# A change to a kernel

A Trainium2 kernel in Tile for eight cores. Each change is traced through the code before it is run; then its result is given, and at the end why.

## The inputs

From the reference program:

~~~python
kernel_name = 'mk_vit_tower_postln_d1_tok_img768_r4_ef3a3f'
~~~

The reference program's inputs, by name, type and shape, before any split over the cores:

~~~text
x: bfloat16 [32, 3, 64, 64]
L0_tok_W: bfloat16 [192, 768]
L0_tok_b: bfloat16 [192]
L0_attn_in_proj_w: bfloat16 [4, 768, 192]
L0_attn_conv_w: bfloat16 [4, 384, 4]
L0_attn_conv_b: bfloat16 [4, 384]
L0_attn_x_proj_w: bfloat16 [4, 44, 384]
L0_attn_dt_proj_w: bfloat16 [4, 384, 12]
L0_attn_dt_proj_b: bfloat16 [4, 384]
L0_attn_A_log: bfloat16 [4, 384, 16]
L0_attn_D_param: bfloat16 [4, 384]
L0_attn_out_proj_w: bfloat16 [4, 192, 384]
L0_attn_ln_g: bfloat16 [4, 192]
L0_attn_ln_b: bfloat16 [4, 192]
L0_ffn_Wr: bfloat16 [8, 192]
L0_ffn_Wi: bfloat16 [8, 768, 192]
L0_ffn_bi: bfloat16 [8, 768]
L0_ffn_Wo: bfloat16 [8, 192, 768]
L0_ffn_bo: bfloat16 [8, 192]
~~~

## The kernel

This version passes the check below. Lines that stand in the diff are not repeated here, as marked.

~~~python
import concourse.bass as bass
import concourse.tile as tile
from concourse import mybir
BF = mybir.dt.bfloat16
F32 = mybir.dt.float32
ACT = mybir.ActivationFunctionType
ALU = mybir.AluOpType
PSUM = bass.MemoryType.PSUM
L = 4
DM = 192
DI = 384
NST = 16
R = 12
NTOK = 64
NH = 2
TT = NTOK // NH
NS = TT // 16
GROUPS = [list(range(8))]
def input_shard_spec():
    ax = ("core_a", "core_b", "hbm")
    return {
        "x": (ax, None, None, None),
        "L0_ffn_Wi": (ax, None, None),
        "L0_ffn_bi": (ax, None),
        "L0_ffn_Wo": (ax, None, None),
    }
def kernel(tc, ins, outs):
    nc = tc.nc
    V, S, G, T = nc.vector, nc.scalar, nc.gpsimd, nc.tensor
    act = S.activation
    ins = {k: v[tuple(slice(None) for _ in v.shape)] for k, v in ins.items()}
    outs = [o[tuple(slice(None) for _ in o.shape)] for o in outs]
# ... lines 33 to 39 stand in the diff
        outw = const.tile([96, 2, DI], BF, name="outw")
# ... lines 41 to 54 stand in the diff
        bo = const.tile([8, DM], BF, name="bo")
# ... lines 56 to 101 stand in the diff
        V.memset(eps[:], 1e-5)
        xpad, dA, dblS = [], [], []
        for h in range(NH):
            xp_ = const.tile([128, 3, NS, 19], BF, name=f"xpad{h}")
            V.memset(xp_[:], 0.0)
            xpad.append(xp_)
            da_ = const.tile([128, 3, NST, NS, 16], F32, name=f"dA{h}")
            G.memset(da_[:, :, :, :, 0], 0.0)
            dA.append(da_)
# ... lines 111 to 134 stand in the diff
            psB = mctx.enter_context(tc.tile_pool(name="psB", bufs=2, space=PSUM))
            xacc, pm_, py_ = [], [], []
            for h in range(NH):
                t = psX.tile([128, 512], F32, name=f"xacc{h}")
                T.matmul(t[:], lhsT=zrow[:, 0:128], rhs=zrow[:], start=True, stop=True, skip_group_check=True)
                xacc.append(t)
                pm_.append(psX.tile([128, 512], F32, name=f"pm{h}"))
                py_.append(psX.tile([128, 512], F32, name=f"py{h}"))
# ... lines 143 to 376 stand in the diff
                mv = work.tile([NTOK, 3], F32, name="mv", tag="mv")
                V.bn_stats(st[:], src)
                V.bn_aggr(mv[:, 0:2], st[:])
                act(mv[:, 2:3], mv[:, 1:2], ACT.Ln, bias=eps[0:NTOK])
                act(mv[:, 2:3], mv[:, 2:3], ACT.Exp, scale=-0.5)
                V.tensor_scalar(out=dst, in0=src, scalar1=mv[:, 0:1], scalar2=mv[:, 2:3], op0=ALU.subtract, op1=ALU.mult)
            layernorm(h_sb[:], tacc)
        with ExitStack() as fctx:
            psM = fctx.enter_context(tc.tile_pool(name="psM", bufs=3, space=PSUM))
            psN = fctx.enter_context(tc.tile_pool(name="psN", bufs=1, space=PSUM))
            psQ = fctx.enter_context(tc.tile_pool(name="psQ", bufs=2, space=PSUM))
            pt = psQ.tile([96, 2, NTOK], F32, name="Q", tag="Q")
            for c in range(2):
                T.transpose(pt[:, c, :], h_sb[:, c * 96:(c + 1) * 96], identf[0:NTOK, 0:NTOK])
            hsend = const.tile([97, 2, NTOK], BF, name="hsend")
            V.memset(hsend[96:97], 1.0)
            hTf = const.tile([96, 2, NTOK], F32, name="hTf")
            V.tensor_copy(hsend[0:96], pt[:])
            S.copy(hTf[:], pt[:])
            hall = const.tile([97, 8, 2, NTOK], BF, name="hall")
            with tc.collective(replica_groups=GROUPS, shared_outs=[hall[:]], sems=1) as cc:
                (recv,) = cc.sems
                inc = cc.remote_dma_broadcast_einops(hall[:], hsend[:], remote_sem=recv, repeat="R p c t -> S p R c t")
                cc.wait_inc(recv, inc, acquire=[hall[:]])
            pl = psQ.tile([NTOK, 8], F32, name="Q", tag="Q")
            for c in range(2):
                T.matmul(pl[:], lhsT=hTf[:, c, :], rhs=wrT[:, c, :], start=c == 0, stop=c == 1)
            lg = const.tile([NTOK, 8], F32, name="lg")
            mx = const.tile([NTOK, 8], F32, name="mx")
            sm2 = const.tile([NTOK, 4], F32, name="sm2")
            ex = const.tile([NTOK, 8], F32, name="ex")
            wgt = const.tile([NTOK, 8], BF, name="wgt")
            V.tensor_copy(lg[:], pl[:])
            V.max(mx[:], lg[:])
            V.tensor_scalar(out=sm2[:, 0:1], in0=mx[:, 0:1], scalar1=-1.0, scalar2=None, op0=ALU.mult)
            act(ex[:], lg[:], ACT.Exp, bias=sm2[:, 0:1])
            act(sm2[:, 1:2], mx[:, 1:2], ACT.Exp, bias=sm2[:, 0:1])
            act(sm2[:, 2:3], sm2[:, 1:2], ACT.Ln, bias=1.0)
            act(sm2[:, 3:4], sm2[:, 2:3], ACT.Exp, scale=-1.0)
            V.scalar_tensor_tensor(out=ex[:], in0=lg[:], scalar=mx[:, 1:2], in1=ex[:], op0=ALU.is_ge, op1=ALU.mult)
            V.tensor_scalar(out=wgt[:], in0=ex[:], scalar1=sm2[:, 3:4], scalar2=None, op0=ALU.mult)
            pw = psQ.tile([8, NTOK], BF, name="Q", tag="Q")
            T.transpose(pw[:], wgt[:], ident[0:NTOK, 0:NTOK])
            wT = const.tile([8, NTOK], BF, name="wT")
            V.tensor_copy(wT[:], pw[:])
            pwb = psQ.tile([96, 8, NTOK], F32, name="Q", tag="Q")
            for e in range(8):
                T.matmul(pwb[:, e, :], lhsT=ident[0:8, e:e + 1].to_broadcast([8, 96]), rhs=wT[:], start=True, stop=True)
            wb = const.tile([96, 8, NTOK], BF, name="wb")
            V.tensor_copy(wb[:], pwb[:])
            S.preload_act_table_set("gelu_and_others")
            ff = const.tile([128, 6, 512], BF, name="ff")
            pn = psN.tile([96, 2, 512], F32, name="N", tag="N")
            for f in range(6):
                pm = psM.tile([128, 512], F32, name="M", tag="M")
                for c in range(2):
                    kk = 97 if c == 0 else 96
                    T.matmul(pm[:].rearrange("p (r t) -> p r t", r=8), lhsT=wiT[0:kk, c, f * 128:(f + 1) * 128], rhs=hall[0:kk, :, c, :], start=c == 0, stop=c == 1)
                act(ff[:, f, :], pm[:], ACT.Gelu)
            for f in range(6):
                for o in range(2):
                    T.matmul(pn[:, o, :], lhsT=woT[:, f, o * 96:(o + 1) * 96], rhs=ff[:, f, :], start=f == 0, stop=f == 5)
            S.preload_act_table_set("natural_log_exp_and_others")
            part = const.tile([96, 2, 512], BF, name="part")
            V.tensor_copy(part[:, 0, :], pn[:, 0, :])
            S.copy(part[:, 1, :], pn[:, 1, :])
            got = const.tile([96, 8, 2, NTOK], BF, name="got")
            with tc.collective(replica_groups=GROUPS, shared_outs=[got[:]], sems=1) as cc:
                (recv,) = cc.sems
                inc = cc.remote_dma_broadcast_einops(got[:], part[:], remote_sem=recv, rearrange="R p c (S t) -> S p R c t")
                cc.wait_inc(recv, inc, acquire=[got[:]])
            prod = const.tile([96, 8, 2, NTOK], BF, name="prod")
            V.tensor_tensor(out=prod[:], in0=got[:], in1=wb[:].unsqueeze(2).to_broadcast([96, 8, 2, NTOK]), op=ALU.mult)
            pf = psQ.tile([NTOK, DM], F32, name="Q", tag="Q")
            T.matmul(pf[:], lhsT=wT[:], rhs=bo[:], start=True, stop=False, skip_group_check=True)
            for r in range(8):
                for c in range(2):
                    T.matmul(pf[:, c * 96:(c + 1) * 96], lhsT=prod[:, r, c, :], rhs=ident[0:96, 0:96], start=False, stop=r == 7, skip_group_check=True)
            v = const.tile([NTOK, DM], F32, name="v")
            V.tensor_tensor(out=v[:], in0=pf[:], in1=h_sb[:], op=ALU.add)
            res = const.tile([NTOK, DM], BF, name="res")
            layernorm(res[:], v[:])
            every = const.tile([NTOK, 8, DM], BF, name="every")
            with tc.collective(replica_groups=GROUPS, shared_outs=[every[:]], sems=1) as cc:
                (recv,) = cc.sems
                inc = cc.remote_dma_broadcast_einops(every[:], res[:], remote_sem=recv, repeat="R p f -> S p R f")
                cc.wait_inc(recv, inc, acquire=[every[:]])
            nc.sync.dma_start(out=outs[0].rearrange("(r b) t f -> (b t) r f", r=8), in_=every[:])
~~~

## The check

Each version is built for the chip and then run in the instruction-level simulator with its race detector on. The run must end, and the outputs must be finite and agree with the reference within bounds. A version can fail by a data race, a semaphore race, a deadlock, NaN or inf, wrong values, a read of memory that it has not written, or a refusal by the build. The simulator fills memory that was never written with NaN and refuses most reads of bytes that still belong to an earlier tile. Tile gives a tile its slot at its first write; tiles of one tag take their slots in the order in which the code first writes them, while other ready work may be reordered; a deadlock over slots is found when the kernel is built. The race detector takes semaphore waits and drains, with what follows from them, as order. Queue order serves between TensorE's matmuls and transposes, except in the row-tile case below; on another engine it does not order a compute instruction's write after an earlier compute instruction's read, whatever the distance. It also counts as data races, when nothing orders them, two engines on one PSUM bank and 32-partition quadrant, reads included; two matmuls from different row tiles of one tiling mode into one bank and quadrant; and two Pool instructions in which different Q7 cores both read or both write the same 16 partitions, the cores being counted from each operand's start partition. A wait on an engine's compute instruction covers its earlier compute instructions. Most reads of SBUF or PSUM bytes last written under another tensor's name are refused, padding included.

## Change 1, to the kernel above

~~~diff
--- before.py
+++ after.py
@@ -33,7 +33,6 @@
     from contextlib import ExitStack
     with ExitStack() as ctx:
         const = ctx.enter_context(tc.tile_pool(name="const", bufs=1))
-        S.preload_act_table_set("natural_log_exp_and_others")
         xr = const.tile([16, 3, 1024], BF, name="xr")
         tokw = const.tile([96, 2, 768], BF, name="tokw")
         inw = const.tile([128, 6, DM], BF, name="inw")
@@ -41,14 +40,14 @@
         convw = const.tile([128, L, 3, 4], BF, name="convw")
         xpw = const.tile([44, L, DI], BF, name="xpw")
         dtw = const.tile([128, L, 3, R], BF, name="dtw")
-        dtwT = const.tile([64, L, 3, 128], BF, name="dtwT")
+        dtb = const.tile([128, L, 3], BF, name="dtb")
         alog = const.tile([128, L, 3, NST], BF, name="alog")
         dpar = const.tile([128, L, 3], BF, name="dpar")
         lng = const.tile([TT, L, DM], BF, name="lng")
         rows = const.tile([1, L * DI + L * DM + DM], BF, name="rows")
         o_cb, o_lb, o_tb = 0, L * DI, L * DI + L * DM
         my_in = const.tile([128, 3, DM], BF, name="my_in")
-        my_out = const.tile([96, DI], BF, name="my_out")
+        my_out = const.tile([96, 2, DI], BF, name="my_out")
         wi = const.tile([128, 6, DM], BF, name="wi")
         wo = const.tile([96, 2, 768], BF, name="wo")
         wr = const.tile([8, DM], BF, name="wr")
@@ -56,46 +55,48 @@
         wiT = const.tile([97, 2, 768], BF, name="wiT")
         def ld(out, in_, q=nc.sync):
             q.dma_start(out=out, in_=in_)
-        for b in range(4):
-            ld(xr[b * 4:(b + 1) * 4], ins["x"][b].rearrange("c (h y) w -> h c (y w)", y=16), (nc.sync, nc.scalar)[b % 2])
+        for c in range(3):
+            for b in range(4):
+                if c == 0:
+                    ld(xr[b * 4:(b + 1) * 4], ins["x"][b].rearrange("c (h y) w -> h c (y w)", y=16), (nc.sync, nc.scalar)[b % 2])
         ld(tokw[:], ins["L0_tok_W"].rearrange("(c p) f -> p c f", p=96))
-        ld(inw[:].rearrange("p (s c) h -> p s c h", s=2), ins["L0_attn_in_proj_w"][0].rearrange("(s p c) h -> p s c h", p=128, s=2))
-        ld(rows[:, o_tb:o_tb + DM], ins["L0_tok_b"].unsqueeze(0), nc.scalar)
-        ld(convw[:], ins["L0_attn_conv_w"].rearrange("l (p c) k -> p l c k", p=128), nc.scalar)
-        ld(outw[:], ins["L0_attn_out_proj_w"][0].rearrange("(c p) i -> p c i", p=96))
-        ld(rows[:, o_cb:o_cb + L * DI], ins["L0_attn_conv_b"].rearrange("l d -> (l d)").unsqueeze(0), nc.scalar)
+        ld(inw[:].rearrange("p (s c) h -> p s c h", s=2), ins["L0_attn_in_proj_w"][0].rearrange("(s p c) h -> p s c h", p=128, s=2), nc.scalar)
+        ld(convw[:], ins["L0_attn_conv_w"].rearrange("l (p c) k -> p l c k", p=128))
+        ld(rows[:, o_tb:o_tb + DM], ins["L0_tok_b"].unsqueeze(0))
         xps = ins["L0_attn_x_proj_w"].rearrange("l e i -> e l i")
-        ld(xpw[0:32], xps[12:44])
-        ld(xpw[32:44], xps[0:12])
+        ld(xpw[0:32], xps[12:44], nc.scalar)
+        ld(xpw[32:44], xps[0:12], nc.scalar)
+        ld(rows[:, o_cb:o_cb + L * DI], ins["L0_attn_conv_b"].rearrange("l d -> (l d)").unsqueeze(0))
         ld(dtw[:], ins["L0_attn_dt_proj_w"].rearrange("l (p c) r -> p l c r", p=128))
-        for l in range(L):
-            ld(dtwT[44:45, l], ins["L0_attn_dt_proj_b"][l].rearrange("(p c) -> c p", p=128).unsqueeze(0), (nc.sync, nc.scalar)[l % 2])
+        ld(dtb[:], ins["L0_attn_dt_proj_b"].rearrange("l (p c) -> p l c", p=128))
+        pid = nc.sync.partition_id()
+        ld(my_in[:], ins["L0_attn_in_proj_w"].rearrange("l (s p c) h -> (l s) p c h", p=128, s=2)[bass.ds(pid, 1)].rearrange("o p c h -> (o p) c h"))
         ld(alog[:], ins["L0_attn_A_log"].rearrange("l (p c) n -> p l c n", p=128))
         ld(dpar[:], ins["L0_attn_D_param"].rearrange("l (p c) -> p l c", p=128))
+        ld(outw[:], ins["L0_attn_out_proj_w"][0].rearrange("(c p) i -> p c i", p=96))
+        lay = nc.sync.snap(pid // 2) if hasattr(nc.sync, "snap") else pid // 2
+        ld(my_out[:], ins["L0_attn_out_proj_w"].rearrange("l (s p) i -> l p s i", p=96)[bass.ds(lay, 1)].rearrange("o p s i -> (o p) s i"))
         ld(rows[:, o_lb:o_lb + L * DM], ins["L0_attn_ln_b"].rearrange("l d -> (l d)").unsqueeze(0))
         ld(lng[:], ins["L0_attn_ln_g"].unsqueeze(0).to_broadcast([TT, L, DM]))
-        pid = nc.sync.partition_id()
-        ld(my_in[:], ins["L0_attn_in_proj_w"].rearrange("l (s p c) h -> (l s) p c h", p=128, s=2)[bass.ds(pid, 1)].rearrange("o p c h -> (o p) c h"))
-        ld(my_out[:], ins["L0_attn_out_proj_w"].rearrange("l (s p) i -> (l s) p i", p=96)[bass.ds(pid, 1)].rearrange("o p i -> (o p) i"))
         ld(wi[:], ins["L0_ffn_Wi"][0].rearrange("(p f) h -> p f h", p=128))
         ld(wo[:], ins["L0_ffn_Wo"][0].rearrange("(c p) f -> p c f", p=96))
         ld(wr[:], ins["L0_ffn_Wr"])
         ld(bo[:], ins["L0_ffn_bo"])
         ld(wiT[96:97, 0, :].rearrange("o (f p) -> o f p", f=6), ins["L0_ffn_bi"].rearrange("o (p f) -> o f p", p=128))
+        EN = mybir.EngineType
+        ctx.enter_context(tc.manual_schedule(engines={EN.PE, EN.Activation, EN.DVE, EN.Pool}))
+        S.preload_act_table_set("natural_log_exp_and_others")
         identf = const.tile([128, 128], F32, name="identf")
         ident = const.tile([128, 128], BF, name="ident")
         G.memset(identf[:], 0.0)
         G.affine_select(out=identf[:], in_=identf[:], compare_op=ALU.not_equal, fill=1.0, base=0,
                         pattern=[[-1, 128]], channel_multiplier=1)
-        V.tensor_copy(ident[:], identf[:])
+        zrow = const.tile([1, 512], BF, name="zrow")
+        V.memset(zrow[:], 0.0)
         ones = const.tile([1, NTOK], BF, name="ones")
         V.memset(ones[:], 1.0)
         twos = const.tile([1, NTOK], BF, name="twos")
         V.memset(twos[:], 2.0)
-        ones96 = const.tile([96, 1], BF, name="ones96")
-        V.memset(ones96[:], 1.0)
-        zrow = const.tile([1, 512], BF, name="zrow")
-        V.memset(zrow[:], 0.0)
         c40 = const.tile([128, 1], F32, name="c40")
         V.memset(c40[:], 40.0)
         eps = const.tile([128, 1], F32, name="eps")
@@ -111,24 +112,34 @@
             db_ = const.tile([64, TT], BF, name=f"dblS{h}")
             V.memset(db_[:], 1.0)
             dblS.append(db_)
+        V.tensor_copy(ident[:], identf[:])
+        sel = const.tile([32, NST], BF, name="sel")
+        V.tensor_tensor(out=sel[:], in0=ident[0:32, 0:16], in1=ident[0:32, 16:32], op=ALU.add)
+        sel2 = const.tile([32, 2, 128], BF, name="sel2")
+        selc = const.tile([32, 2], F32, name="selc")
+        V.reduce_sum(selc[:, 0:1], identf[0:32, 0:16], axis=mybir.AxisListType.X)
+        V.reduce_sum(selc[:, 1:2], identf[0:32, 16:32], axis=mybir.AxisListType.X)
+        V.tensor_copy(sel2[:], selc[:].unsqueeze(2).to_broadcast([32, 2, 128]))
         tokT = const.tile([128, 6, DM], BF, name="tokT")
         pT = const.tile([128, 6, NTOK], BF, name="pT")
         pT2 = const.tile([128, 6, NTOK], BF, name="pT2")
         inwT = const.tile([96, 2, 768], BF, name="inwT")
-        outwR = const.tile([128, 3, DM], BF, name="outwR")
-        outC = const.tile([128, L, 3, DM], BF, name="outC")
-        osum = const.tile([128, L, 3], F32, name="osum")
+        junk = const.tile([128, DM], BF, name="junk")
+        outC = const.tile([128, 3, DM], BF, name="outC")
         xpwT = const.tile([128, L, 3, 44], BF, name="xpwT")
-        diag = const.tile([128, L, 3, 4, 128], BF, name="diag")
-        convwf = const.tile([128, L, 3, 4], F32, name="convwf")
+        dtw13 = const.tile([128, L, 3, R + 1], BF, name="dtw13")
+        dtwT = const.tile([64, L, 3, 128], BF, name="dtwT")
+        diag = const.tile([128, L, 3, 5, 128], BF, name="diag")
+        convwf = const.tile([128, L, 3, 5], F32, name="convwf")
         eA = const.tile([128, L, 3, NST], F32, name="eA")
         woT = const.tile([128, 6, DM], BF, name="woT")
         wrT = const.tile([96, 2, 8], F32, name="wrT")
-        WSH = 2 * DI + 3 * 96 + 4
-        wsh = const.tile([128, WSH], BF, name="wsh")
-        wall = const.tile([128, 8, WSH], BF, name="wall")
-        G.memset(wsh[96:128, :], 0.0)
+        wshi = const.tile([96, 2 * DI], BF, name="wshi")
+        walli = const.tile([96, 8, 2 * DI], BF, name="walli")
+        wsho = const.tile([128, 3, DM], BF, name="wsho")
+        wallo = const.tile([128, 8, 3, DM], BF, name="wallo")
         work = ctx.enter_context(tc.tile_pool(name="work", bufs=2))
+        big = ctx.enter_context(tc.tile_pool(name="big", bufs=1))
         h_sb = const.tile([NTOK, DM], F32, name="h_sb")
         with ExitStack() as mctx:
             psX = mctx.enter_context(tc.tile_pool(name="psX", bufs=1, space=PSUM))
@@ -143,234 +154,305 @@
             TOK0 = 2 * TT
             xr2 = const.tile([16, 3, 4, 256], BF, name="xr2")
             for c in range(3):
-                cp = (V.tensor_copy, V.tensor_copy, S.copy)[c]
-                cp(xr2[:, c].rearrange("p w (y x) -> p w y x", y=16), xr[:, c, :].rearrange("p (y w x) -> p w y x", y=16, w=4))
+                V.tensor_copy(xr2[:, c].rearrange("p w (y x) -> p w y x", y=16), xr[:, c, :].rearrange("p (y w x) -> p w y x", y=16, w=4))
             pp = psB.tile([128, 6, NTOK], BF, name="B", tag="B")
             for c in range(3):
                 for yh in range(2):
                     for wx in range(4):
                         T.transpose(pp[:, c * 2 + yh, wx * 16:(wx + 1) * 16], xr2[:, c, wx, yh * 128:(yh + 1) * 128], ident[0:16, 0:16])
             ppv = pp[:].rearrange("p k (w t) -> p k t w", w=4)
-            V.tensor_copy(pT[:].rearrange("p k (t w) -> p k t w", w=4), ppv)
-            S.mul(pT2[:].rearrange("p k (t w) -> p k t w", w=4), ppv, 2.0)
             for k in range(6):
                 cc, yh = k // 2, k % 2
                 if k % 3 == 0:
-                    tw = psB.tile([128, 3, DM], BF, name="B", tag="B")
+                    tw = psB.tile([128, 3, DM], BF, name="B", tag="B") if k == 0 else py_[1][:, 0:288].bitcast(BF).rearrange("p (k d) -> p k d", k=3)
                 for e in range(2):
                     src = tokw[:, e, :].rearrange("p (y x c) -> p c y x", y=16, x=16)[:, cc, yh * 8:(yh + 1) * 8, :]
                     T.transpose(tw[:, k % 3, e * 96:(e + 1) * 96], src, ident[0:96, 0:96])
-                if k % 3 == 2:
-                    (V.tensor_copy if k == 2 else S.copy)(tokT[:, k - 2:k + 1, :], tw[:])
-            for h in range(NH):
+                if k == 2:
+                    S.copy(tokT[:, 0:3, :], tw[:])
+                    V.tensor_copy(pT[:].rearrange("p k (t w) -> p k t w", w=4), ppv)
+                if k == 5:
+                    V.tensor_copy(tokT[:, 3:6, :], tw)
+            S.mul(pT2[:].rearrange("p k (t w) -> p k t w", w=4), ppv, 2.0)
+            def embed(h):
                 ts_ = slice(h * TT, (h + 1) * TT)
                 for c in range(2):
                     dst = xacc[h][0:96, c * TT:(c + 1) * TT]
                     for k in range(6):
                         T.matmul(dst, lhsT=tokT[:, k, c * 96:(c + 1) * 96], rhs=pT[:, k, ts_], start=False, stop=False, skip_group_check=True)
                     T.matmul(dst, lhsT=rows[:, o_tb + c * 96:o_tb + (c + 1) * 96], rhs=ones[:, 0:TT], start=False, stop=True, skip_group_check=True)
-            for c in range(2):
-                t = psB.tile([96, 768], BF, name="B", tag="B")
-                for e in range(6):
-                    T.transpose(t[:, e * 128:(e + 1) * 128], inw[:, e, c * 96:(c + 1) * 96], ident[:])
-                (S.copy if c else V.tensor_copy)(inwT[:, c, :], t[:])
-            V.tensor_copy(convwf[:], convw[:])
-            for c in range(3):
-                for k in range(4):
-                    V.tensor_scalar(out=diag[:, 0, c, k, :], in0=ident[:], scalar1=convwf[:, 0, c, k:k + 1], scalar2=None, op0=ALU.mult)
-            t = psB.tile([128, L * 3, 44], BF, name="B", tag="B")
-            for l in range(L):
+            def prep_in0():
+                for c in range(2):
+                    t = psB.tile([96, 768], BF, name="B", tag="B")
+                    for e in range(6):
+                        T.transpose(t[:, e * 128:(e + 1) * 128], inw[:, e, c * 96:(c + 1) * 96], ident[:])
+                    if c:
+                        S.copy(inwT[:, c, :], t[:])
+                    else:
+                        V.tensor_copy(inwT[:, c, :], t[:])
+            def prep_conv0():
+                V.tensor_copy(convwf[:, :, :, 0:4], convw[:])
                 for c in range(3):
-                    T.transpose(t[:, l * 3 + c, :], xpw[:, l, :].rearrange("e (p c) -> e c p", c=3)[:, c, :], ident[0:44, 0:44])
-            V.tensor_copy(xpwT[:].rearrange("p l c e -> p (l c) e"), t[:])
-            V.tensor_scalar(out=eA[:], in0=alog[:], scalar1=80.0, scalar2=None, op0=ALU.min)
-            act(eA[:], eA[:], ACT.Exp)
-            for g in range(2):
+                    for k in range(4):
+                        V.tensor_scalar(out=diag[:, 0, c, k, :], in0=ident[:], scalar1=convwf[:, 0, c, k:k + 1], scalar2=None, op0=ALU.mult)
+            def prep_xp():
+                t = psB.tile([128, L * 3, 44], BF, name="B", tag="B")
+                for l in range(L):
+                    for c in range(3):
+                        T.transpose(t[:, l * 3 + c, :], xpw[:, l, :].rearrange("e (p c) -> e c p", c=3)[:, c, :], ident[0:44, 0:44])
+                S.copy(xpwT[:].rearrange("p l c e -> p (l c) e"), t[:])
+            def prep_dt(g):
+                if g == 0:
+                    G.tensor_copy(dtw13[:, :, :, 0:R], dtw[:])
+                    G.tensor_copy(dtw13[:, :, :, R], dtb[:])
                 t = psB.tile([64, 2, 3, 128], BF, name="B", tag="B")
                 for l in range(2):
                     for c in range(3):
-                        T.transpose(t[32:44, l, c, :], dtw[:, g * 2 + l, c, :], ident[:])
-                (S.copy if g else V.tensor_copy)(dtwT[32:44, g * 2:g * 2 + 2], t[32:44])
-            def center(l, src):
-                G.tensor_tensor(out=outC[:, l].rearrange("p c (s o) -> p s c o", s=2)[:, 0], in0=src(0), in1=osum[:, l, :].unsqueeze(2).to_broadcast([128, 3, 96]), op=ALU.subtract)
-                G.tensor_tensor(out=outC[:, l].rearrange("p c (s o) -> p s c o", s=2)[:, 1], in0=src(1), in1=osum[:, l, :].unsqueeze(2).to_broadcast([128, 3, 96]), op=ALU.subtract)
-            def prep_out0():
+                        T.transpose(t[32:45, l, c, :], dtw13[:, g * 2 + l, c, :], ident[:])
+                V.tensor_copy(dtwT[32:45, g * 2:g * 2 + 2], t[32:45])
+            def prep_A():
+                V.tensor_scalar(out=eA[:], in0=alog[:], scalar1=80.0, scalar2=None, op0=ALU.min)
+                act(eA[:], eA[:], ACT.Exp)
+                V.tensor_copy(convwf[:, :, :, 4], dpar[:])
+                for c in range(3):
+                    V.tensor_scalar(out=diag[:, 0, c, 4, :], in0=ident[:], scalar1=convwf[:, 0, c, 4:5], scalar2=None, op0=ALU.mult)
+            def prep_diag(l, c):
+                G.tensor_tensor(out=diag[:, l, c], in0=ident[:].unsqueeze(1).to_broadcast([128, 5, 128]),
+                                in1=convwf[:, l, c, :].unsqueeze(2).to_broadcast([128, 5, 128]), op=ALU.mult)
+            def prep_out(dst, src):
                 t = psB.tile([128, 3, DM], BF, name="B", tag="B")
                 for c in range(3):
                     for o in range(2):
-                        T.transpose(t[:, c, o * 96:(o + 1) * 96], outw[:, o, :].rearrange("e (p c) -> e c p", c=3)[:, c, :], ident[0:96, 0:96])
+                        T.transpose(t[:, c, o * 96:(o + 1) * 96], src[:, o, :].rearrange("e (p c) -> e c p", c=3)[:, c, :], ident[0:96, 0:96])
+                mn = work.tile([128, 3], F32, name="mn", tag="mn")
                 for c in range(3):
-                    act(outwR[:, c, :], t[:, c, :], ACT.Copy, accum_out=osum[:, 0, c:c + 1])
-                G.tensor_scalar(out=osum[:, 0, :], in0=osum[:, 0, :], scalar1=1.0 / DM, scalar2=0.0, op0=ALU.mult, op1=ALU.add)
-                center(0, lambda s: outwR[:, :, s * 96:(s + 1) * 96])
-            def prep_shard():
+                    act(junk[:], t[:, c, :], ACT.Copy, scale=1.0 / DM, accum_out=mn[:, c:c + 1])
+                for c in range(3):
+                    V.tensor_scalar(out=dst[:, c, :], in0=t[:, c, :], scalar1=mn[:, c:c + 1], scalar2=None, op0=ALU.subtract)
+            def prep_in_shard():
                 for c in range(2):
                     t = psB.tile([96, DI], BF, name="B", tag="B")
                     for e in range(3):
                         T.transpose(t[:, e * 128:(e + 1) * 128], my_in[:, e, c * 96:(c + 1) * 96], ident[:])
-                    (S.copy if c else V.tensor_copy)(wsh[0:96, c * DI:(c + 1) * DI], t[:])
-                t = psB.tile([128, 3, 96], BF, name="B", tag="B")
-                for c in range(3):
-                    T.transpose(t[:, c, :], my_out[:].rearrange("e (p c) -> e c p", c=3)[:, c, :], ident[0:96, 0:96])
-                V.tensor_copy(wsh[:, 2 * DI:2 * DI + 288].rearrange("p (c o) -> p c o", c=3), t[:])
-                t = psB.tile([128, 4], F32, name="B", tag="B")
-                T.matmul(t[:, 3:4], lhsT=zrow[:, 0:128], rhs=zrow[:, 0:1], start=True, stop=True)
-                for c in range(3):
-                    T.matmul(t[:, c:c + 1], lhsT=my_out[:].rearrange("e (p c) -> e c p", c=3)[:, c, :], rhs=ones96[:], start=True, stop=True)
-                V.tensor_copy(wsh[:, 2 * DI + 288:], t[:])
-                with tc.collective(replica_groups=GROUPS, shared_outs=[wall[:]], sems=1) as cc:
-                    (recv,) = cc.sems
-                    inc = cc.remote_dma_broadcast_einops(wall[:], wsh[:], remote_sem=recv, repeat="R p f -> S p R f")
-                    cc.wait_inc(recv, inc, acquire=[wall[:]])
-            def prep_layer(l):
-                for c in range(3):
-                    G.tensor_tensor(out=diag[:, l, c], in0=ident[:].unsqueeze(1).to_broadcast([128, 4, 128]),
-                                    in1=convwf[:, l, c, :].unsqueeze(2).to_broadcast([128, 4, 128]), op=ALU.mult)
-                so = 2 * DI + 288
-                G.tensor_tensor(out=osum[:, l, :], in0=wall[:, 2 * l, so:so + 3], in1=wall[:, 2 * l + 1, so:so + 3], op=ALU.add)
-                G.tensor_scalar(out=osum[:, l, :], in0=osum[:, l, :], scalar1=1.0 / DM, scalar2=0.0, op0=ALU.mult, op1=ALU.add)
-                center(l, lambda s: wall[:, 2 * l + s, 2 * DI:so].rearrange("p (c o) -> p c o", c=3))
+                    V.tensor_copy(wshi[:, c * DI:(c + 1) * DI], t[:])
+            cx = ExitStack()
+            ccs = {}
+            def send_in():
+                ccs["cc"] = cc = cx.enter_context(tc.collective(replica_groups=GROUPS, shared_outs=[walli[:], wallo[:]], sems=2))
+                ccs["inc"] = cc.remote_dma_broadcast_einops(walli[:], wshi[:], remote_sem=cc.sems[0], repeat="R p f -> S p R f")
+            def send_out():
+                cc = ccs["cc"]
+                ccs["inco"] = cc.remote_dma_broadcast_einops(wallo[:], wsho[:], remote_sem=cc.sems[1], repeat="R p c f -> S p R c f")
+            def wait_in():
+                ccs["cc"].wait_inc(ccs["cc"].sems[0], ccs["inc"], acquire=[walli[:]])
+            def wait_out():
+                ccs["cc"].wait_inc(ccs["cc"].sems[1], ccs["inco"], acquire=[wallo[:]])
+                cx.close()
             def w_in(l, s, c, e):
                 if l == 0:
                     return inwT[:, c, s * DI + e * 128:s * DI + (e + 1) * 128]
-                return wall[0:96, 2 * l + s, c * DI + e * 128:c * DI + (e + 1) * 128]
+                return walli[0:96, 2 * l + s, c * DI + e * 128:c * DI + (e + 1) * 128]
+            def w_out(l, c):
+                return outC[:, c, :] if l == 0 else wallo[:, 2 * l, c, :]
             def layer(l, h):
                 pm, pyo = pm_[h], py_[h]
                 seq = lambda a: a.rearrange("p e (s t) -> p e s t", s=NS)
-                p_xi = pm[:, 0:3 * TT].rearrange("p (e t) -> p e t", e=3)
-                p_cv = pm[:, 3 * TT:6 * TT].rearrange("p (e t) -> p e t", e=3)
-                p_z = pm[:, 6 * TT:9 * TT].rearrange("p (e t) -> p e t", e=3)
-                p_dt = pm[:, 9 * TT:12 * TT].rearrange("p (e t) -> p e t", e=3)
+                blk = lambda i: pm[:, i * 3 * TT:(i + 1) * 3 * TT].rearrange("p (e t) -> p e t", e=3)
+                p_xi, p_cv, p_z, p_dt = blk(0), blk(1), blk(2), blk(3)
                 p_db = pm[0:44, 12 * TT:13 * TT]
                 p_y = pyo[:, 0:3 * TT].rearrange("p (e t) -> p e t", e=3)
                 p_o = pyo[0:TT, 3 * TT:3 * TT + DM]
-                xT = work.tile([96, 2, TT], BF, name="xT", tag=f"xT{h}")
-                S.copy(xT[:].rearrange("p c t -> p (c t)"), xacc[h][0:96, 0:2 * TT])
-                for e in range(3):
-                    for c in range(2):
-                        T.matmul(p_xi[:, e, :], lhsT=w_in(l, 0, c, e), rhs=xT[:, c, :], start=c == 0, stop=c == 1)
-                S.copy(xpad[h][:, :, :, 3:19], seq(p_xi))
-                for c in range(3):
-                    for k in range(4):
-                        T.matmul(p_cv[:, c, :].rearrange("p (s t) -> p s t", s=NS), lhsT=diag[:, l, c, k, :], rhs=xpad[h][:, c, :, k:k + 16], start=k == 0, stop=False)
-                    T.matmul(p_cv[:, c, :], lhsT=rows[:, o_cb + l * DI:o_cb + (l + 1) * DI].rearrange("o (p c) -> o c p", c=3)[:, c, :], rhs=ones[:, 0:TT], start=False, stop=True)
-                def silu(dst, src, tag):
-                    sg = work.tile([128, 3, TT], F32, name="sg" + tag, tag=f"sg{tag}{h}")
-                    act(sg[:], src, ACT.Relu, bias=c40[:])
-                    act(sg[:], sg[:], ACT.Exp, bias=c40[:], scale=-1.0)
-                    act(sg[:], sg[:], ACT.Ln, bias=1.0)
-                    act(sg[:], sg[:], ACT.Exp, scale=-1.0)
-                    V.tensor_tensor(out=dst, in0=src, in1=sg[:], op=ALU.mult)
-                xc = work.tile([128, 3, TT], BF, name="xc", tag=f"xc{h}")
-                silu(xc[:], p_cv, "x")
-                for c in range(3):
-                    T.matmul(p_db, lhsT=xpwT[:, l, c, :], rhs=xc[:, c, :], start=c == 0, stop=c == 2)
-                S.copy(dblS[h][0:44, :], p_db)
-                for c in range(3):
-                    T.matmul(p_dt[:, c, :], lhsT=dtwT[32:45, l, c, :], rhs=dblS[h][32:45, :], start=True, stop=True)
-                sa = work.tile([128, 3, TT], F32, name="sa", tag=f"sa{h}")
-                act(sa[:], p_dt, ACT.Abs)
-                act(sa[:], sa[:], ACT.Exp, scale=-1.0)
-                sl = work.tile([128, 3, TT], F32, name="sl", tag=f"sl{h}")
-                act(sl[:], sa[:], ACT.Ln, bias=1.0)
-                su = work.tile([128, 3, TT], F32, name="su", tag=f"su{h}")
-                V.tensor_scalar(out=su[:], in0=sa[:], scalar1=1.0, scalar2=1.0, op0=ALU.add, op1=ALU.subtract)
-                sm = work.tile([128, 3, TT], F32, name="sm", tag=f"sm{h}")
-                V.scalar_tensor_tensor(out=sm[:], in0=p_dt, scalar=0.0, in1=sa[:], op0=ALU.max, op1=ALU.add)
-                V.tensor_tensor(out=sl[:], in0=sl[:], in1=su[:], op=ALU.subtract)
-                dt = work.tile([128, 3, TT], F32, name="dt", tag=f"dt{h}")
-                V.scalar_tensor_tensor(out=dt[:], in0=sl[:], scalar=0.0, in1=sm[:], op0=ALU.min, op1=ALU.add)
-                bc = work.tile([128, 2, NST, TT], BF, name="bc", tag=f"bc{h}")
+                W = lambda shape, dt_, nm: (big if nm in ("E", "bc", "dtA", "dBu", "hs") else work).tile(shape, dt_, name=nm, tag=f"{nm}{h}")
+                xT = W([96, 2, TT], BF, "xT")
+                sgx, sgz = W([128, 3, TT], F32, "sgx"), W([128, 3, TT], F32, "sgz")
+                xc, zs, sz, yz, u = (W([128, 3, TT], BF, n) for n in ("xc", "zs", "sz", "yz", "u"))
+                sa, sl, su, sm, sr, dt = (W([128, 3, TT], F32, n) for n in ("sa", "sl", "su", "sm", "sr", "dt"))
+                E = W([32, NST, TT], BF, "E")
+                bc = W([128, 2, NST, TT], BF, "bc")
+                dtA = W([128, 3, NST, NS, 15], F32, "dtA")
+                dBu, hs = W([128, 3, NST, TT], BF, "dBu"), W([128, 3, NST, TT], BF, "hs")
+                sq, ss, zt = W([TT, DM], F32, "sq"), W([TT, 2], F32, "ss"), W([TT, DM], BF, "zt")
+                pb = {}
+                def proj(s, dst):
+                    for e in range(3):
+                        for c in range(2):
+                            T.matmul(dst[:, e, :], lhsT=w_in(l, s, c, e), rhs=xT[:, c, :], start=c == 0, stop=c == 1)
+                def conv():
+                    for c in range(3):
+                        for k in range(4):
+                            T.matmul(seq(p_cv)[:, c], lhsT=diag[:, l, c, k, :], rhs=xpad[h][:, c, :, k:k + 16], start=k == 0, stop=False)
+                        T.matmul(p_cv[:, c, :], lhsT=rows[:, o_cb + l * DI:o_cb + (l + 1) * DI].rearrange("o (p c) -> o c p", c=3)[:, c, :], rhs=ones[:, 0:TT], start=False, stop=True)
+                def xproj():
+                    for c in range(3):
+                        T.matmul(p_db, lhsT=xpwT[:, l, c, :], rhs=xc[:, c, :], start=c == 0, stop=c == 2)
+                def dtproj():
+                    for c in range(3):
+                        T.matmul(p_dt[:, c, :], lhsT=dtwT[32:45, l, c, :], rhs=dblS[h][32:45, :], start=True, stop=True)
                 def expand(j):
-                    pb = psB.tile([128, NST, TT], F32, name="B", tag="B")
-                    for n in range(NST):
-                        T.matmul(pb[:, n, :], lhsT=ident[0:32, j * NST + n:j * NST + n + 1].to_broadcast([32, 128]), rhs=dblS[h][0:32, :], start=True, stop=True)
-                    S.copy(bc[:, j], pb[:])
-                expand(0)
-                dtA = work.tile([128, 3, NST, NS, 15], F32, name="dtA", tag="dtA")
-                dtv = seq(dt[:])
-                u = work.tile([128, 3, TT], BF, name="u", tag=f"u{h}")
-                for c in range(3):
-                    (V if c == 0 else G).tensor_tensor(
-                        out=dtA[:, c], in0=dtv[:, c, :, 1:16].unsqueeze(1).to_broadcast([128, NST, NS, 15]),
+                    pb[j] = psB.tile([128, NST, TT], F32, name="B", tag="B")
+                    T.matmul(pb[j][:], lhsT=sel2[:, j, :], rhs=E[:], start=True, stop=True)
+                def mk_dtA(c, eng):
+                    eng.tensor_tensor(
+                        out=dtA[:, c], in0=seq(dt[:])[:, c, :, 1:16].unsqueeze(1).to_broadcast([128, NST, NS, 15]),
                         in1=eA[:, l, c, :].unsqueeze(2).unsqueeze(3).to_broadcast([128, NST, NS, 15]), op=ALU.mult)
+                def mk_dA(c):
                     act(dA[h][:, c, :, :, 1:16], dtA[:, c], ACT.Exp, scale=-1.0)
-                    if c == 0:
-                        V.tensor_tensor(out=u[:], in0=dt[:], in1=xc[:], op=ALU.mult)
-                expand(1)
-                dBu = work.tile([128, 3, NST, TT], BF, name="dBu", tag=f"dBu{h}")
-                hs = work.tile([128, 3, NST, TT], BF, name="hs", tag=f"hs{h}")
-                xcD = work.tile([128, 3, TT], BF, name="xcD", tag=f"xcD{h}")
-                G.tensor_tensor(out=xcD[:], in0=xc[:], in1=dpar[:, l, :].unsqueeze(2).to_broadcast([128, 3, TT]), op=ALU.mult)
-                T.matmul(p_y, lhsT=ident[:], rhs=xcD[:], start=True, stop=False, skip_group_check=True)
-                for c in range(3):
+                def mk_dBu(c):
                     V.tensor_tensor(out=dBu[:, c], in0=u[:, c].unsqueeze(1).to_broadcast([128, NST, TT]), in1=bc[:, 0], op=ALU.mult)
-                for c in range(3):
+                def scan(c):
                     V.tensor_tensor_scan(out=hs[:, c].rearrange("p n t -> p (n t)"),
                                          data0=dA[h][:, c].rearrange("p n s t -> p (n s t)"),
                                          data1=dBu[:, c].rearrange("p n t -> p (n t)"),
                                          initial=0.0, op0=ALU.mult, op1=ALU.add)
-                    (G if c < 2 else V).tensor_tensor(out=dBu[:, c], in0=hs[:, c], in1=bc[:, 1], op=ALU.mult)
-                    for n in range(NST):
-                        T.matmul(p_y[:, c, :], lhsT=ident[:], rhs=dBu[:, c, n, :], start=False, stop=n == NST - 1, skip_group_check=True)
-                for e in range(3):
-                    for c in range(2):
-                        T.matmul(p_z[:, e, :], lhsT=w_in(l, 1, c, e), rhs=xT[:, c, :], start=c == 0, stop=c == 1)
-                sz = work.tile([128, 3, TT], BF, name="sz", tag=f"sz{h}")
-                silu(sz[:], p_z, "z")
-                yz = work.tile([128, 3, TT], BF, name="yz", tag=f"yz{h}")
-                V.tensor_tensor(out=yz[:], in0=p_y, in1=sz[:], op=ALU.mult)
-                for c in range(3):
-                    T.matmul(p_o, lhsT=yz[:, c, :], rhs=outC[:, l, c, :], start=c == 0, stop=c == 2, skip_group_check=True)
-                sq = work.tile([TT, DM], F32, name="sq", tag=f"sq{h}")
-                ss = work.tile([TT, 2], F32, name="ss", tag=f"ss{h}")
-                act(sq[:], p_o, ACT.Square, accum_out=ss[:, 0:1])
-                act(ss[:, 1:2], ss[:, 0:1], ACT.Ln, bias=eps[0:TT], scale=1.0 / DM)
-                act(ss[:, 1:2], ss[:, 1:2], ACT.Exp, scale=-0.5)
-                zt = work.tile([TT, DM], BF, name="zt", tag=f"zt{h}")
-                V.scalar_tensor_tensor(out=zt[:], in0=p_o, scalar=ss[:, 1:2], in1=lng[:, l, :], op0=ALU.mult, op1=ALU.mult)
-                lb = o_lb + l * DM
-                if l < L - 1:
-                    for c in range(2):
-                        dst = xacc[h][0:96, c * TT:(c + 1) * TT]
-                        T.matmul(dst, lhsT=rows[:, lb + c * 96:lb + (c + 1) * 96], rhs=ones[:, 0:TT], start=False, stop=False, skip_group_check=True)
-                        T.matmul(dst, lhsT=zt[:, c * 96:(c + 1) * 96], rhs=ident[0:TT, 0:TT], start=False, stop=True, skip_group_check=True)
-                dst = xacc[0][h * TT:(h + 1) * TT, TOK0:TOK0 + DM]
-                T.matmul(dst, lhsT=ident[0:TT, 0:TT], rhs=zt[:], start=False, stop=True, skip_group_check=True)
-            def prep_tok():
+                def hC(c, eng):
+                    eng.tensor_tensor(out=dBu[:, c], in0=hs[:, c], in1=bc[:, 1], op=ALU.mult)
+                def skip_D():
+                    for c in range(3):
+                        T.matmul(p_y[:, c, :], lhsT=diag[:, l, c, 4, :], rhs=xc[:, c, :], start=c == 0, stop=False, skip_group_check=True)
+                def ysum(c0, c1, n0, n1):
+                    for n in range(n0, n1):
+                        T.matmul(p_y[:, c0:c1, :], lhsT=ident[:], rhs=dBu[:, c0:c1, n, :], start=False, stop=n == NST - 1, skip_group_check=True)
+                def oproj():
+                    for c in range(3):
+                        T.matmul(p_o, lhsT=yz[:, c, :], rhs=w_out(l, c), start=c == 0, stop=c == 2, skip_group_check=True)
+                def resid():
+                    lb = o_lb + l * DM
+                    if l < L - 1:
+                        for c in range(2):
+                            dst = xacc[h][0:96, c * TT:(c + 1) * TT]
+                            T.matmul(dst, lhsT=zt[:, c * 96:(c + 1) * 96], rhs=ident[0:TT, 0:TT], start=False, stop=True, skip_group_check=True)
+                    dst = xacc[0][h * TT:(h + 1) * TT, TOK0:TOK0 + DM]
+                    T.matmul(dst, lhsT=ident[0:TT, 0:TT], rhs=zt[:], start=False, stop=True, skip_group_check=True)
+                def resid_b():
+                    lb = o_lb + l * DM
+                    if l < L - 1:
+                        for c in range(2):
+                            dst = xacc[h][0:96, c * TT:(c + 1) * TT]
+                            T.matmul(dst, lhsT=rows[:, lb + c * 96:lb + (c + 1) * 96], rhs=ones[:, 0:TT], start=False, stop=False, skip_group_check=True)
+                E40 = 2.3538526683702e17
+                stt = V.scalar_tensor_tensor
+                return [
+                    (0.0, lambda: S.copy(xT[:].rearrange("p c t -> p (c t)"), xacc[h][0:96, 0:2 * TT])),
+                    (0.35, lambda: proj(0, p_xi)),
+                    (0.75, lambda: S.copy(xpad[h][:, :, :, 3:19], seq(p_xi))),
+                    (0.8, lambda: proj(1, p_z)),
+                    (1.1, conv),
+                    (1.15, resid_b),
+                    (2.1, lambda: act(sgx[:], p_cv, ACT.Relu, bias=c40[:])),
+                    (2.4, lambda: act(sgx[:], sgx[:], ACT.Exp, scale=-1.0)),
+                    (2.65, lambda: act(sgx[:], sgx[:], ACT.Ln, bias=1.0, scale=E40)),
+                    (2.95, lambda: act(sgx[:], sgx[:], ACT.Exp, scale=-1.0)),
+                    (3.3, lambda: V.tensor_tensor(out=xc[:], in0=p_cv, in1=sgx[:], op=ALU.mult)),
+                    (3.35, lambda: act(sgz[:], p_z, ACT.Relu, bias=c40[:])),
+                    (3.6, lambda: act(sgz[:], sgz[:], ACT.Exp, scale=-1.0)),
+                    (3.7, xproj),
+                    (4.0, lambda: S.copy(dblS[h][0:44, :], p_db)),
+                    (4.1, lambda: act(sgz[:], sgz[:], ACT.Ln, bias=1.0, scale=E40)),
+                    (4.2, lambda: G.tensor_tensor(out=E[:], in0=dblS[h][0:32, :].unsqueeze(1).to_broadcast([32, NST, TT]), in1=sel[:].unsqueeze(2).to_broadcast([32, NST, TT]), op=ALU.mult)),
+                    (4.3, dtproj),
+                    (4.35, lambda: act(sgz[:], sgz[:], ACT.Exp, scale=-1.0)),
+                    (4.6, lambda: act(sa[:], p_dt, ACT.Abs)),
+                    (4.9, lambda: act(sa[:], sa[:], ACT.Exp, scale=-1.0)),
+                    (5.15, lambda: act(sl[:], sa[:], ACT.Ln, bias=1.0)),
+                    (5.15, lambda: V.tensor_scalar(out=su[:], in0=sa[:], scalar1=1.0, scalar2=1.0, op0=ALU.add, op1=ALU.subtract)),
+                    (5.2, lambda: S.copy(zs[:], p_z)),
+                    (5.3, lambda: stt(out=sm[:], in0=p_dt, scalar=0.0, in1=sa[:], op0=ALU.max, op1=ALU.add)),
+                    (5.35, lambda: G.tensor_tensor(out=sz[:], in0=zs[:], in1=sgz[:], op=ALU.mult)),
+                    (5.4, lambda: expand(0)),
+                    (5.5, lambda: V.tensor_tensor(out=sr[:], in0=sm[:], in1=su[:], op=ALU.subtract)),
+                    (5.7, lambda: V.tensor_tensor(out=dt[:], in0=sl[:], in1=sr[:], op=ALU.add)),
+                    (5.85, lambda: expand(1)),
+                    (5.85, lambda: S.copy(bc[:, 0], pb[0][:])),
+                    (5.9, lambda: mk_dtA(0, V)),
+                    (5.9, lambda: mk_dtA(1, G)),
+                    (6.5, lambda: V.tensor_tensor(out=u[:], in0=dt[:], in1=xc[:], op=ALU.mult)),
+                    (6.5, lambda: mk_dA(0)),
+                    (6.7, lambda: mk_dBu(0)),
+                    (6.85, lambda: mk_dtA(2, G)),
+                    (7.0, lambda: mk_dA(1)),
+                    (7.05, lambda: scan(0)),
+                    (7.45, lambda: S.copy(bc[:, 1], pb[1][:])),
+                    (7.95, lambda: mk_dA(2)),
+                    (8.2, lambda: mk_dBu(1)),
+                    (8.2, lambda: hC(0, G)),
+                    (8.5, lambda: scan(1)),
+                    (9.0, skip_D),
+                    (9.6, lambda: mk_dBu(2)),
+                    (9.65, lambda: hC(1, G)),
+                    (9.95, lambda: scan(2)),
+                    (10.85, lambda: ysum(0, 2, 0, 8)),
+                    (11.1, lambda: hC(2, V)),
+                    (11.3, lambda: ysum(0, 2, 8, 16)),
+                    (11.6, lambda: ysum(2, 3, 0, 8)),
+                    (12.0, lambda: ysum(2, 3, 8, 16)),
+                    (12.4, lambda: V.tensor_tensor(out=yz[:], in0=p_y, in1=sz[:], op=ALU.mult)),
+                    (12.7, oproj),
+                    (13.2, lambda: act(sq[:], p_o, ACT.Square, accum_out=ss[:, 0:1])),
+                    (13.5, lambda: act(ss[:, 1:2], ss[:, 0:1], ACT.Ln, bias=eps[0:TT], scale=1.0 / DM)),
+                    (13.75, lambda: act(ss[:, 1:2], ss[:, 1:2], ACT.Exp, scale=-0.5)),
+                    (14.0, lambda: stt(out=zt[:], in0=p_o, scalar=ss[:, 1:2], in1=lng[:, l, :], op0=ALU.mult, op1=ALU.mult)),
+                    (14.4, resid),
+                ]
+            def prep_tok(part):
                 tok_dst = xacc[0][0:NTOK, TOK0:TOK0 + DM]
-                for k in range(6):
-                    T.matmul(tok_dst, lhsT=pT2[:, k, :], rhs=tokT[:, k, :], start=False, stop=False, skip_group_check=True)
+                if part < 2:
+                    for k in range(part * 3, part * 3 + 3):
+                        T.matmul(tok_dst, lhsT=pT2[:, k, :], rhs=tokT[:, k, :], start=False, stop=False, skip_group_check=True)
+                    return
                 T.matmul(tok_dst, lhsT=twos[:], rhs=rows[:, o_tb:o_tb + DM], start=False, stop=False, skip_group_check=True)
                 for l in range(L):
                     T.matmul(tok_dst, lhsT=ones[:], rhs=rows[:, o_lb + l * DM:o_lb + (l + 1) * DM], start=False, stop=l == L - 1, skip_group_check=True)
-            def prep_ffn():
-                for c in range(2):
-                    t = psB.tile([96, 768], BF, name="B", tag="B")
-                    for f in range(6):
-                        T.transpose(t[:, f * 128:(f + 1) * 128], wi[:, f, c * 96:(c + 1) * 96], ident[:])
-                    S.copy(wiT[0:96, c, :], t[:])
-                for g in range(2):
-                    t = psB.tile([128, 3, DM], BF, name="B", tag="B")
-                    for f in range(3):
-                        for o in range(2):
-                            T.transpose(t[:, f, o * 96:(o + 1) * 96], wo[:, o, :].rearrange("e (p f) -> e f p", f=6)[:, g * 3 + f, :], ident[0:96, 0:96])
-                    S.copy(woT[:, g * 3:g * 3 + 3, :], t[:])
+            def prep_wi(c):
+                t = psB.tile([96, 768], BF, name="B", tag="B")
+                for f in range(6):
+                    T.transpose(t[:, f * 128:(f + 1) * 128], wi[:, f, c * 96:(c + 1) * 96], ident[:])
+                S.copy(wiT[0:96, c, :], t[:])
+            def prep_wo(g):
+                t = psB.tile([128, 3, DM], BF, name="B", tag="B")
+                for f in range(3):
+                    for o in range(2):
+                        T.transpose(t[:, f, o * 96:(o + 1) * 96], wo[:, o, :].rearrange("e (p f) -> e f p", f=6)[:, g * 3 + f, :], ident[0:96, 0:96])
+                S.copy(woT[:, g * 3:g * 3 + 3, :], t[:])
+            def prep_wr():
                 t = psB.tile([96, 2, 8], BF, name="B", tag="B")
                 for c in range(2):
                     T.transpose(t[:, c, :], wr[:, c * 96:(c + 1) * 96], ident[0:8, 0:8])
                 S.copy(wrT[:], t[:])
-            prep_out0()
-            prep_shard()
-            layer(0, 0)
-            prep_tok()
-            layer(0, 1)
+            P = 7.5
+            prog = [
+                (-2.0, lambda: embed(0)),
+                (-1.5, prep_in0),
+                (-1.4, lambda: embed(1)),
+                (-1.0, prep_conv0),
+                (0.9, prep_xp),
+                (1.2, lambda: prep_dt(0)),
+                (3.36, prep_A),
+                (2.2, lambda: prep_dt(1)),
+                (2.5, prep_in_shard),
+                (5.0, send_in),
+                (8.0, lambda: prep_out(outC, outw)),
+                (9.6, lambda: prep_out(wsho, my_out)),
+                (10.5, send_out),
+                (2 * P - 0.1, wait_in),
+                (4 * P + 3.0, wait_out),
+                (2 * P + 2.2, lambda: prep_tok(0)),
+                (3 * P + 2.2, lambda: prep_tok(1)),
+                (4 * P + 2.2, lambda: prep_tok(2)),
+                (4 * P + 2.7, lambda: prep_wi(0)),
+                (5 * P + 2.2, lambda: prep_wi(1)),
+                (5 * P + 2.5, prep_wr),
+                (6 * P + 2.2, lambda: prep_wo(0)),
+                (7 * P + 2.2, lambda: prep_wo(1)),
+            ]
             for l in range(1, L):
-                prep_layer(l)
-                if l == 2:
-                    prep_ffn()
+                for c in range(3):
+                    prog.append((3.9 + l * 0.01, lambda l=l, c=c: prep_diag(l, c)))
+            for l in range(L):
                 for h in range(NH):
-                    layer(l, h)
+                    prog += [((2 * l + h) * P + t, f) for t, f in layer(l, h)]
+            prog.sort(key=lambda e: e[0])
+            for _, f in prog:
+                f()
             tacc = xacc[0][0:NTOK, TOK0:TOK0 + DM]
             def layernorm(dst, src):
                 st = work.tile([NTOK, 6], F32, name="st", tag="st")
~~~

### Trace

1. The diff, in its order.
   - Loads: DMA queues are reshuffled. `dtb` replaces the `dtwT[44:45]` loads. `my_out` grows to `[96, 2, DI]` and is loaded at `lay = pid // 2`.
   - `tc.manual_schedule` covers PE, Activation, DVE and Pool, and the table preload moves below it.
   - Constants: `sel`, `sel2`, `selc`, `dtw13`, a five-tap `diag` and a fifth `convwf` column are new. `outC` covers only layer 0.
   - `wsh`/`wall` split into `wshi`/`walli` and `wsho`/`wallo`; pool `big` (bufs=1) is added.
   - Embed: the second `tw` lives in `py_[1]`, bitcast.
   - Preparations become functions, and one collective has two semaphores with separate sends and waits.
   - `layer` returns a timed list; `prog` is sorted by time and emitted.

2. Loads. `ld(xr[...])` runs only for `c == 0`, b = 0..3, so it fills 16 partitions with all three channels, as before. `my_out` holds both 96-row halves of layer pid//2: cores 0 and 1 hold layer 0, cores 2 and 3 layer 1. `w_out` takes `wallo[:, 2 * l, c, :]`, so l=1 takes core 2 and l=3 takes core 6. The index is right.

3. Is the dt bias row still at row 44? `dtw13` has 13 columns: 0..11 weights, 12 the bias. Its transpose fills `t[32:45]`, and the copy writes `dtwT[32:45]`. `dblS` is memset to 1.0 and only rows 0:44 are overwritten, so row 44 is one. This closes on `S.copy(dblS[h][0:44, :], p_db)`.

4. Does the new expand give the same rows? `sel[k,n]` is 1 where k mod 16 = n; `sel2[k,j,:]` is 1 where k lies in half j. The sum over k of `sel2*E` at (j,n,t) is `dblS[16j+n,t]`. The output is 16×32 = 512 fp32, one full bank. Correct.

5. The bitcast `tw`: 288 fp32 columns are 576 bf16 = 3×192, within `py_[1]`. Its V copy follows k=5 and comes before any `p_y` write for h=1. Later `skip_D` sets `start=c == 0` for c=0 only. The Trainium skill's PSUM page says such a matmul clears the whole bank's bits over the written quadrants, so c=1 and c=2 overwrite and later `ysum` matmuls add. `oproj` starts its group after `yz` has read `p_y`. Clean.

6. The `pm` bank: `proj(1)` at 0.8 precedes `conv` at 1.1, and each column group finishes before the next `start`. Bits cleared under finished groups lose no data. `dtproj` uses rows 32..44 in this bank, but its rhs comes from a ScalarE copy of `p_db`, which waits on `xproj`; the preceding matmuls of this bank are therefore complete.

7. Can `psB`, with two slots, deadlock? `expand(0)` at 5.4 and `expand(1)` at 5.85 hold both until the copies at 5.85 and 7.45. For layer offsets 0, 7.5, 15, 22.5, 30, 37.5, 45 and 52.5 the windows are 5.4–7.45, 12.9–14.95, 20.4–22.45, 27.9–29.95, 35.4–37.45 and so on. The other `psB` users in the timed list stand at -1.5, 0.9, 1.2, 2.2, 2.5, 8.0, 9.6, 32.7, 39.7, 40.0, 47.2 and 54.7. None falls inside a window, and each evacuates at once. No cycle.

8. Sigmoid: Relu(x+40), then exp(-r), then Ln(1 + e^40·exp(-r)), then Exp(-). For x > -40 this is 1/(1+e^-x), finite. `sr = sm - su`, `dt = sl + sr` is the same softplus without the clamp. Closed.

9. Layer-0 preparation against use: `prep_in0` -1.5 before `proj` 0.35; `prep_xp` 0.9 before 3.7; `prep_dt` 1.2 before 4.3; `prep_A` 3.36 before `prep_diag` 3.91 and `mk_dtA` 5.9; `prep_out(outC)` 8.0 before `oproj` 12.7. All precede.

10. `big` with bufs=1: `(1,0)` first writes `E` at 19.2, after the last read of `(0,0)` at about 12. It orders safely.

11. Does each gathered weight arrive, with its wait, before its reader? For `walli`: `send_in` at 5.0, `wait_in` at 2P-0.1 = 14.9. The first reader is `proj(0, ...)` of l=1, h=0 at 15 + 0.35 = 15.35. The wait precedes it.

12. The same question for `wallo`. `send_out` is at 10.5 and `wait_out` at `4 * P + 3.0` = 33.0. The first reader is `oproj` of l=1, h=0, whose offset is (2·1+0)·7.5 = 15, so it stands at 15 + 12.7 = 27.7, reading `rhs=w_out(l, c)` = `wallo[:, 2, c, :]`. That is before 33.0. The sorted list emits this matmul first. The next reader, h=1, is at 22.5 + 12.7 = 35.2, after the wait; later ones are after it too. Exactly one group of three matmuls precedes the wait.

13. Does anything else order these reads after the arrival? `wait_in` waits on `cc.sems[0]` and acquires only `walli[:]`. The remote writes into `wallo` count on `cc.sems[1]`, and the only wait on it is in `wait_out`. The Trainium skill's DMA page says that the full semaphore count is what shows data has landed; the completion of the `walli` broadcast does not show that of the later `wallo` broadcast. Local waits on `wsho` show nothing of core 2's write. Nothing closes this.

14. What shows first? The send lies far ahead of 27.7, so the bytes may well be there and finite. The remote write into `wallo` and PE's read stay unordered on any timing. If the data were late, the read would meet unwritten bytes; a builder refusing an unacquired read is not visible in the lines.

15. Weighing: the early read of `wallo` by layer 1's first half is certain from the printed times, and the other places close. The forecast is a data race between the incoming broadcast and the `oproj` matmul, with a read of unwritten memory as the second possibility.

Verdict before the run: it fails with a data race (chance of passing: 5 in 100).

### Result

The version failed with a data race.

~~~text
concourse.bass_interp.WorkerRaceCondition: Worker process crashed during simulation: 1 (exit code 1), 2 (exit code 1), 3 (exit code 1), 4 (exit code 1), 5 (exit code 1), 6 (exit code 1), 8 (exit code 1)
Worker 1 raised bass_rust.RaceCondition: Multi-core race on wallo_199: prior op issued by core 2, current op issued by core 0 (detected on core 0)
READ(wallo_199) without proper synchronization with prior op WRITE(wallo_199) that updates collective_1_88 to 8, but this READ only waited on collective_1_88 >= 0.
Prior Instruction I-705 :  PL RemoteDMABroadcastHostgenTriggerAnt wait:S[DVE_88]>=59 out=[dt.bfloat16@wallo_199_set:[[4608, 128], [1, 4608]]] in=[dt.bfloat16@wsho_198_set:[[576, 128], [1, 576]]] contiguous_bytes=1152 remote_sem=102 remote_sem_name=collective_1_88 local_sem_update=SyncUpdate(sync_type='semaphore', id=120, ant_name='DMAHOSTGEN2_88', update_mode='sem-add-imm', update_value=16, update_reg=None) src_stride_d=0 src_stride_i=262144 src_stride_j=0 dst_stride_s=1152 dst_stride_i=262144 dst_stride_j=0 dim_i=128 dim_j=1 dst_shared=False cce=0 cce_dtype=0 replica_group_size=8 port_peer_on [cut]
Current Instruction I-1014 :  PE Matmult wait:S[DMAHOSTGEN0_88]>=16 out=[dt.float32@py0_216_set+96:[[512, 32], [1, 192]]] in=[dt.bfloat16@wallo_199_set+1152:[[4608, 128], [1, 192]], dt.bfloat16@yz_317_set:[[96, 128], [1, 32]]] start_tensor_calc=True stop_tensor_calc=False tile_size=(128, 32) tile_position=(0, 0) ldweights=False  layer=timed_kernel
Prior Instruction Traceback:
File "kernel.py", line 455, in kernel
f()
File "kernel.py", line 245, in send_out
ccs["inco"] = cc.remote_dma_broadcast_einops(wallo[:], wsho[:], remote_sem=cc.sems[1], repeat="R p c f -> S p R c f")
Cur
~~~

## Trying a fix

Step 12 found it: I-1014 is layer 1's first `oproj` matmul; offset 1152 is `wallo[:, 2]`, 2·3·192, and `py0` is half 0. Step 13 explains the count of 0 against core 2's 8 in I-705. `wait_out` must be emitted after 10.5 and before 27.7.

~~~diff
--- before.py
+++ after.py
@@ -435,5 +435,5 @@
                 (10.5, send_out),
                 (2 * P - 0.1, wait_in),
-                (4 * P + 3.0, wait_out),
+                (3 * P + 3.0, wait_out),
                 (2 * P + 2.2, lambda: prep_tok(0)),
                 (3 * P + 2.2, lambda: prep_tok(1)),
~~~

At 3P + 3.0 = 25.5 the wait is declared after `send_out` and `wait_in`, and before every `oproj` that reads `wallo`, at 27.7, 35.2 and later. Those reads then wait for the count. No tile or slot moves, and `cx.close()` follows both declarations. The declaration holds no engine, so a new deadlock is unlikely. What remains is a fault in the second half of the kernel that the early stop hid, or values out of bounds. Chance of passing: 88 in 100.

The patched version passed the check.

The run confirms that declaring the wait at 25.5 removes the reported race and that the order hid no second failure under this check; the patched version was not run on a chip. The patch cures the fault: the layer 1 reads of half 0 gain a wait on the gathered bytes. It keeps both sends and both semaphores apart. It gives up only the unguarded early read, and the printed code shows no other place to mend.

## Why change 1 failed

The rule that decides the case is settled from the tools' source: `cc.wait_inc` executes nothing by default and holds no engine, and of this core's accesses of the `acquire=` buffers only the later ones wait for the count. A matmul traced earlier gets no wait on it. Before the change, `prep_shard` called `wait_inc` right after its one broadcast into `wall`, and it ran ahead of every layer, so all reads of `wall` were later accesses.

On a chip this could do harm too: the printed code leaves PE with no wait on a peer's write, so a late core 2 would give layer 1 bytes that have not landed. How often that happens is not run.

The trace in hindsight. The forecast was right. Step 12 decided it, and step 13 closed the other orders by noting that `wait_in` acquires only `walli[:]`. Both hold. Step 11 holds as well: `walli` is declared at 14.9, ahead of its first reader. Step 14 left open whether the builder would refuse the unacquired read; the result settles that it built, and the detector spoke first. The patched version differs from the failing one only in the wait's time, so its pass shows that nothing questioned in steps 3 to 10 fails this check. Step 15's second possibility, a read of unwritten memory, is the same early read, which the patched version makes wait.

To carry over. When a hand-timed program list places a collective's `wait_inc` apart from its send, compute the emission time of the first read of the gathered bytes in each acquired buffer and check that the wait is emitted before it, since an access emitted earlier gets no wait on it.
